# A change to a kernel

A Trainium2 kernel in raw Bass. Each change is traced through the code before it is run; then its result is given, and at the end why.

## The inputs

From the reference program:

~~~python
kernel_name = 'mk_seq_preln_d1_jaxref_r8_1a4e0c'
~~~

The reference program's inputs, by name, type and shape:

~~~text
L0_attn_x: float32 [1, 2048, 128]
L0_attn_W_spin: float32 [128, 128]
L0_attn_b_spin: float32 [128]
L0_attn_W_global: float32 [128, 128]
L0_attn_W_J: float32 [128, 128]
L0_attn_beta: float32 [1]
L0_ffn_w_ln1: float32 [128]
L0_ffn_Wq: float32 [128, 1024]
L0_ffn_Wkva: float32 [128, 48]
L0_ffn_Wkvb: float32 [16, 512]
L0_ffn_Wo: float32 [1024, 128]
L0_ffn_w_ln2: float32 [128]
L0_ffn_Wgate: float32 [128, 8]
L0_ffn_expert_bias: float32 [8]
L0_ffn_Wg: float32 [8, 128, 64]
L0_ffn_Wu: float32 [8, 128, 64]
L0_ffn_Wd: float32 [8, 64, 128]
L0_ffn_sWg: float32 [1, 128, 64]
L0_ffn_sWu: float32 [1, 128, 64]
L0_ffn_sWd: float32 [1, 64, 128]
~~~

## The kernel

This version passes the check below. Parts that the changes do not touch are left out, as marked.

~~~python
from contextlib import ExitStack
import concourse.bass as bass
from concourse import mybir
from concourse.alu_op_type import AluOpType as ALU
F32 = mybir.dt.float32
F32R = mybir.dt.float32r
U32 = mybir.dt.uint32
ACT = mybir.ActivationFunctionType
AX = mybir.AxisListType
P = 128
N = 2048
NB = N // P
GB = 4
NG = NB // GB
BANK = 512
H = 16
HG = 4
LAT = 16
ROPE = 32
NOPE = 32
KD = LAT + ROPE
VW = 32
EXPERT_BLOCKS = ((0, 4), (4, 4), (8, 4), (12, 3), (15, 1))
E = 8
EI = 64
EPS = 1e-5
BIG = 1e30
SCALE_A = 1.0 / float(P) ** 0.5
SCALE_B = 0.125
SLOTS = 16
AV_LAG = 3
Y_LAG = 2
PREP = 50
X_LAG = 8
ROW_LAG = 2
NM_LEAD = 6
ST_BANKS = (0, 1)
MX_BANKS = (2, 4, 5)
SB, MB = len(ST_BANKS), len(MX_BANKS)
def key_blocks(i):
    return [i] + list(range(i))
EARLY = 8
EMPTIES = {"lt": "dve", "xr": "act", "qp": "act", "tq": "act", "tk": "act", "nm": "act", "yt": "dve", "yn": "act", "yo": "dve",
           "hx": "act", "lg": "dve", "eg": "gate", "eu": "dve", "ec": "dve", "ed": "dve"}
def plan_layers():
    def project(i):
        return [("xr", i), ("qp", i, 0), ("qp", i, 1)]
    def stack(i):
        return [("tk", i)] + [("tq", i, g) for g in range(4)]
    def maxima(i):
        return [("mx", i, h, c) for h in range(H) for c in range(i // 4 + 1)]
    def experts(t):
        steps = [("hx", t), ("lg", t), ("eg", t, 0), ("lx", t), ("eu", t, 0), ("ra", t), ("rb", t), ("rt", t), ("eg", t, 1), ("eu", t, 1)]
        steps += [("eg", t, 2), ("eu", t, 2), ("ec", t, 0), ("eg", t, 3), ("eu", t, 3), ("ec", t, 1), ("eg", t, 4), ("eu", t, 4)]
        return steps + [("ec", t, 2), ("ec", t, 3), ("ed", t)]
    early = {}
    for n, steps in ((10, project(0)), (11, project(1) + stack(0)), (12, project(2) + stack(1)), (13, project(3) + stack(2))):
        for m, step in enumerate(steps):
            early[n, m] = step
    first, second = maxima(0), maxima(1)
    plan = []
    for n in range(NB // 2):
        plan += [("lf", n)] + first[2 * n:2 * n + 2]
    plan.append(("nr", 0))
    for n in range(NB // 2):
        plan += [("lf", NB // 2 + n)] + second[2 * n:2 * n + 2]
        if n == 1:
            plan.append(("nm", 0))
    plan += [("nr", 1), ("st", 0, 0, 0), ("nm", 1)]
    late = []
    slot = 0
    side = []
    for i in range(NB):
        tiles = [(g, j) for j in key_blocks(i) for g in range(4)]
        count = len(tiles)
        y_lag = min(Y_LAG, i + 1)
        by = max(1, count - NM_LEAD, count * 6 // 10)
        maxi = maxima(i + 1) if 1 <= i < NB - 1 else []
        if i < 2:
            maxi = maxima(2)[:H // 2] if i == 0 else maxima(2)[H // 2:]
        prep = (stack(i + 2) if 1 <= i < NB - 2 else []) + (project(i + 3) if 1 <= i < NB - 3 else [])
        prep_by = max(1, count * PREP // 100)
        starts = [first for first, _ in EXPERT_BLOCKS]
        if i in starts[1:]:
            t, start = starts.index(i) - 1, slot + AV_LAG + 4 * Y_LAG + X_LAG
            end = slot + 4 * sum(range(i + 1, i + 1 + EXPERT_BLOCKS[t + 1][1])) - 4
            steps = experts(t)
            side = [(start + (end - start) * n // len(steps), step) for n, step in enumerate(steps)]
        for n, (g, j) in enumerate(tiles):
            if slot > 0:
                plan.append(("st", i, g, j))
            if g == 3:
                wait = AV_LAG + (4 if j == i and i > 0 else 0)
                late.append((slot + wait, len(late), ("av", i, j)))
            if n == count - 1:
                for m, kind in enumerate(("yt", "yn", "yo")):
                    late.append((slot + AV_LAG + (m + 1) * y_lag, 99, (kind, i)))
            plan += [x[2] for x in sorted(late) if x[0] <= slot]
            late = [x for x in late if x[0] > slot]
            plan += maxi[min(n, by) * len(maxi) // by:min(n + 1, by) * len(maxi) // by]
            if n + 1 == by and maxi and i > 0:
                plan.append(("nr", i + 1))
            if n + 1 == min(by + ROW_LAG, count) and maxi and i > 0:
                plan.append(("nm", i + 1))
            plan += prep[min(n, prep_by) * len(prep) // prep_by:min(n + 1, prep_by) * len(prep) // prep_by]
            plan += [step for at, step in side if at == slot]
            if i == 0 and n == 1:
                plan += [("lt",), ("lh",)]
            if i == 8 and n == 24:
                plan.append(("ln",))
            if i == 8 and n == 31:
                plan.append(("ly",))
            slot += 1
    plan += [x[2] for x in sorted(late)] + experts(len(EXPERT_BLOCKS) - 1)
    spaced, gate, turns = [], None, 0
    for step in plan:
        turns += step[0] in EMPTIES
        if gate and (turns == 2 or step == ("eu",) + gate):
            spaced.append(("gc",) + gate)
            gate = None
        spaced.append(step)
        if gate and step[0] == "st":
            spaced.append(("gc",) + gate)
            gate = None
        if step[0] == "eg":
            gate, turns = step[1:], 0
    return early, spaced
def build(nc, x, w_spin, b_spin, w_global, w_j, beta, w_ln1, w_ln2, w_nope, w_all, w_kv, w_out,
          w_gate, e_bias, w_eg, w_eu, w_ed, w_sd, ident, future, iota, cos, sin, out):
    early, plan = plan_layers()
    turn, emptied, tally = {}, [], {"act": 0, "dve": 0, "gate": 0}
    all_steps = [early[at] for at in sorted(early)] + plan
    max_no, tile_no, av_no = {}, {}, {}
    for step in all_steps:
        if step[0] in EMPTIES:
            who = EMPTIES[step[0]]
            tally[who] += 1
            turn[step] = len(emptied)
            emptied.append((who, tally[who]))
        elif step[0] == "mx":
            max_no[step] = len(max_no)
        elif step[0] == "st":
            tile_no[step[1:]] = len(tile_no)
        elif step[0] == "av":
            av_no[step] = len(av_no)
    av_order = {}
    for _, i, j in av_no:
        av_order.setdefault(i, []).append(j)
    tile_keys = {n: key for key, n in tile_no.items()}
    def av_count(n):
        i, _, j = tile_keys[n]
        return av_no["av", i, j] + 1
    def chunk(i, c):
        k0, k1 = c * BANK, min((c + 1) * BANK, (i + 1) * P)
        return k0, k1, (i * P - k0 if k1 == (i + 1) * P else k1 - k0)
    ctx = ExitStack()
    with ctx:
        def sb(name, shape, dt=F32):
            return ctx.enter_context(nc.sbuf_tensor(name, shape, dt))
        def sem(name):
            return ctx.enter_context(nc.semaphore(name))
        psum = ctx.enter_context(nc.psum_tensor("psum", [P, 8, BANK], F32))
# ... lines 163 to 180 left out
        X = sb("X", [P, NB, P]); X1 = X; Y = sb("Y", [P, NB, P]); YR = sb("YR", [P, NB, P])
# ... lines 182 to 196 left out
        def take(count):
            nonlocal used
            used += count
            return region[:, used - count:used]
# ... lines 201 to 269 left out
        def tokens(t):
            return slice(t * BANK, (t + 1) * BANK)
        def group(t):
            return slice(t * GB, (t + 1) * GB)
        def expert_tokens(t):
            first, count = EXPERT_BLOCKS[t]
            return slice(first * P, (first + count) * P)
        def expert_blocks(t):
            first, count = EXPERT_BLOCKS[t]
            return slice(first, first + count)
        def bank4(b):
            return psum[:, b, :].rearrange("p (a c) -> p a c", a=GB)
        def misc(T):
            return psum[:, 7 if T < len(early) else 6 + (T - len(early)) % 2, :]
        def turn_before(T):
            E0 = len(early)
            return T - 1 if 0 < T < E0 else T - 2 if T >= E0 + 2 else None
        def wait_emptied(eng, T):
            who, count = emptied[T]
            eng.wait_ge({"act": act_emptied, "dve": dve_emptied, "gate": gate_copied}[who], count)
        HALVES = ((0, 1 + H // 2), (1 + H // 2, 1 + H))
        ROUTE_STEPS = 12
        @block.sync
        def _(sp):
            for t in range(NG):
                sp.dma_start(X[:, group(t), :], x_view[:, group(t), :]).then_inc(x_in[t], 16)
                if t == 0:
                    sp.dma_start(idn[:], ident).then_inc(idn_in, 16)
            for dst, src in first_loads:
                sp.dma_start(dst[:], src).then_inc(w_in, 16)
            for dst, src in later_loads:
                sp.dma_start(dst[:], src).then_inc(w2_in, 16)
            for step in plan:
                if step[0] == "nm":
                    i = step[1]
# ... lines 305 to 314 left out
        def _(pe):
            def transpose(dst, src):
                rows = src.shape[0]
                return nc.tensor.transpose(dst, src, idn[0:rows, 0:rows])
# ... lines 319 to 332 left out
            def spins_by_tokens(t):
                pe.wait_ge(s_ready, t + 1)
                if t < 2:
                    pe.wait_ge(xnT_ready, NG)
                else:
                    pe.wait_ge(st_ready, t - 1)
                for u in range(GB):
                    last = transpose(psum[:, 4 + t % 2, u * P:(u + 1) * P], sT[:, (GB * t + u) * P:(GB * t + u + 1) * P])
                last.then_inc(st_filled, 1)
            def absorb():
                pe.wait_ge(w2_in, W2)
                pe.wait_ge(kv_placed, 16)
                for k in range(4):
                    last = nc.tensor.matmul(psum[:, 6, k * 64:(k + 1) * 64], wnope[:, k, :], kv_diag[:, k, :], start=True, stop=True)
                last.then_inc(absorb_filled, 1)
                for k in range(4):
                    c = BANK // 2 + (k // 2) * P
                    last = nc.tensor.matmul(psum[64 * (k % 2):64 * (k % 2) + 64, 6, c:c + P], kv_diag[:, k, :],
                                            wout[:, k, :], start=True, stop=True)
                last.then_inc(absorb_filled, 1)
            def global_field():
                pe.wait_ge(mean_step, 3)
                pe.wait_ge(absorb_ready, 2)
                nc.tensor.matmul(psum[:, 6, 0:P], mean_b[:], wgl[:], start=True, stop=True).then_inc(gi_filled, 1)
            def energy(t):
                pe.wait_ge(s_ready, NG)
                if t >= 1:
                    pe.wait_ge(e_ready, t)
                nc.tensor.matmul(psum[:, 7, :], wj[:], sT[:, tokens(t)], start=True, stop=True).then_inc(e_filled, 1)
            def probs_transposed(n, k):
                pe.wait_ge(exp_done, 2 * n + 1 + k // 2)
                if 4 * n + k >= 2:
                    pe.wait_ge(pT_ready, 4 * n + k - 1)
                for m in range(4):
                    last = transpose(psum[:, 4 + k % 2, m * P:(m + 1) * P], prob[:, n % 2, (4 * k + m) * P:(4 * k + m + 1) * P])
                last.then_inc(pT_filled, 1)
            def local_field(t, m0, m1):
                pe.wait_ge(pT_ready, 16 * (t + 1))
                if t == 0 and m0 == 0:
                    pe.wait_ge(gi_ready, 1)
                if 1 <= t < NG - 1 and m0 == 0:
                    pe.wait_ge(z_ready, GB * t)
                for m in range(m0, m1):
                    last = nc.tensor.matmul(psum[:, 6 if t < NG - 1 else 3, :], s_tok[:, m, :], probT[:, t % 2, m, :],
                                            start=(m == 0), stop=(m == NB - 1))
                if m1 == NB:
                    last.then_inc(o_filled, 1)
            def local_field_by_tokens(t, dst):
                pe.wait_ge(oT_ready, t + 1)
                for u in range(GB):
                    last = transpose(dst[:, u * P:(u + 1) * P], oT[:, u * P:(u + 1) * P])
                last.then_inc(ot_filled if t < NG - 1 else filled, 1)
            def follow(step):
                kind, i = step[0], step[1] if len(step) > 1 else None
                T = turn.get(step)
                if T is not None and turn_before(T) is not None:
                    wait_emptied(pe, turn_before(T))
                if kind == "lf":
# ... lines 391 to 425 left out
                elif kind == "st":
                    _, _, g, j = step
                    n = tile_no[i, g, j]
                    if g == 0 and j == i:
                        pe.wait_ge(max_row_in, 16 * (i + 1))
                    if n >= SB:
# ... lines 432 to 437 left out
                elif kind == "av":
                    j = step[2]
                    first, final = j == av_order[i][0], j == av_order[i][-1]
                    if first:
                        pe.wait_ge(acc_emptied, i) if i >= 1 else pe.wait_ge(oT_ready, NG)
                    pe.wait_ge(tile_exp, tile_no[i, 3, j] + 1)
                    if j == i:
# ... lines 445 to 476 left out
                elif kind in ("eg", "eu"):
                    k, width = step[2], EXPERT_BLOCKS[i][1] * P
                    rows, es = (P, slice(2 * k, 2 * k + 2)) if k < 4 else (EI, slice(E, E + 1))
                    nc.tensor.matmul(misc(T)[0:rows, 0:width], (weg if kind == "eg" else weu)[:, es, :], xfT[:, expert_tokens(i)],
                                     start=True, stop=True).then_inc(filled, 1)
                elif kind == "ec":
# ... lines 483 to 487 left out
                elif kind == "ed":
                    wait_emptied(pe, turn["ec", i, 3])
                    pe.wait_ge(sd_half, 2)
                    for u in range(EXPERT_BLOCKS[i][1]):
                        for k in range(5):
                            rows = P if k < 4 else EI
                            last = nc.tensor.matmul(misc(T)[:, u * P:(u + 1) * P], hT[0:rows, k, u * P:(u + 1) * P],
                                                    wed[:, k, :] if k < 4 else wsd[:], start=(k == 0), stop=(k == 4))
                    last.then_inc(filled, 1)
            energy(0)
            spins_by_tokens(0)
            spins_by_tokens(1)
            for t in range(NG):
                for u in range(GB):
                    n = GB * t + u
                    pe.wait_ge(e_ready, t + 1)
                    for half in range(2):
                        if n >= 1:
                            pe.wait_ge(exp_done, 2 * n - 1 + half)
                        for c in (2 * half, 2 * half + 1):
                            last = nc.tensor.matmul(psum[:, c, :], eT[:, t % 2, u * P:(u + 1) * P], sT[:, tokens(c)], start=True, stop=True)
                        last.then_inc(sc_filled, 1)
                    if n == 0:
                        spins_by_tokens(2)
                        spins_by_tokens(3)
                        absorb()
                        pe.wait_ge(st_ready, NG)
                        pe.wait_ge(idr_ready, 1)
                    if n == 1:
                        global_field()
                    if u == 1 and t < NG - 1:
                        energy(t + 1)
                    if t >= 2 and u == 0:
                        local_field_by_tokens(t - 2, psum[:, 6, :])
                    for m in range(EARLY):
                        if m < 4 and n >= 1:
                            probs_transposed(n - 1, m)
                        if m >= 4 and t >= 1:
                            local_field(t - 1, 4 * u + m - 4, 4 * u + m - 3)
                        if (n, m) in early:
                            pe.wait_ge(e_ready, NG)
                            follow(early[n, m])
            for k in range(4):
                probs_transposed(NB - 1, k)
                if k == 1:
                    local_field_by_tokens(NG - 2, psum[:, 6, :])
            pe.wait_ge(exp_done, 2 * NB)
            pe.wait_ge(pT_ready, 4 * NB)
            pe.wait_ge(oT_ready, NG - 1)
            pe.wait_ge(z_ready, GB * (NG - 1))
            pe.wait_ge(const_set, 3)
            pe.wait_ge(k_one_set, 1)
            for step in plan:
                follow(step)
        @block.scalar
        def _(act):
            act.wait_ge(w_in, W1)
            for t in range(NG):
                act.wait_ge(xnT_filled, t + 1)
                nc.scalar.copy(xnT[:, tokens(t)], psum[:, 4 + t % 2, :]).then_inc(xnT_ready, 1)
            for t in range(NG):
                act.wait_ge(s_filled, t + 1)
                nc.scalar.activation(sT[:, tokens(t)], psum[:, 6 + t % 2, :], ACT.Identity, bias=bsp[:],
                                     accum_out=mean_parts[:, t:t + 1]).then_inc(s_ready, 1)
            def absorb():
                act.wait_ge(w2_in, W2)
                act.wait_ge(absorb_filled, 2)
                nc.scalar.copy(wall[:, 1:H + 1, 0:LAT], psum[:, 6, 0:H * LAT].rearrange("p (h r) -> p h r", h=H)).then_inc(absorb_ready, 1)
                nc.scalar.copy(wvo[:], psum[:, 6, BANK // 2:BANK].rearrange("p (k c) -> p k c", k=2)).then_inc(absorb_ready, 1)
            def energy(t):
                act.wait_ge(e_filled, t + 1)
                nc.scalar.mul(eT[:, t % 2, :], psum[:, 7, :], SCALE_A).then_inc(e_ready, 1)
            def probs_transposed(n, k):
                t, u = n // GB, n % GB
                if u == 0 and k == 0 and t >= 2:
                    act.wait_ge(o_filled, t - 1)
                act.wait_ge(pT_filled, 4 * n + k + 1)
                nc.scalar.copy(probT[:, t % 2, 4 * k:4 * k + 4, u * P:(u + 1) * P], bank4(4 + k % 2)).then_inc(pT_ready, 1)
            def field_tanh(t):
                wait_emptied(act, turn["lt",]) if t == NG - 1 else act.wait_ge(z_ready, GB * (t + 1))
                if t >= 1:
                    act.wait_ge(x1_ready, t)
                nc.scalar.activation(th[:], z[:], ACT.Tanh, scale=bet[:]).then_inc(th_ready, 1)
            def follow(step):
                kind, i = step[0], step[1] if len(step) > 1 else None
                T = turn.get(step)
                if T is not None and emptied[T][0] in ("act", "gate"):
                    act.wait_ge(filled, T + 1)
                if kind == "lh":
                    field_tanh(NG - 1)
                elif kind == "xr":
                    nc.scalar.activation(xrT[:, i % 2, :], misc(T)[:, 0:P], ACT.Copy, scale=ln1[:]).then_inc(act_emptied, 1)
                elif kind == "qp":
                    h0, h1 = HALVES[step[2]]
                    if i >= 1:
                        act.wait_ge(q_high, 4 * (i - 1) + 2 * step[2] + 2)
                    nc.scalar.copy(raw[:, h0:h1, :], misc(T)[:, 0:(h1 - h0) * KD].rearrange("p (h d) -> p h d", d=KD)).then_inc(act_emptied, 1)
                elif kind == "tk":
                    nc.scalar.copy(kT[0:2 * KD, 0, i * P:(i + 1) * P], misc(T)[0:2 * KD, 0:P])
                    nc.scalar.copy(kT[0:2 * KD, 1, i * P:(i + 1) * P], misc(T)[0:2 * KD, P:2 * P]).then_inc(act_emptied, 1)
                elif kind == "tq":
                    g = step[2]
                    nc.scalar.copy(qT[0:2 * KD, i % 3, g * BANK:(g + 1) * BANK], misc(T)[0:2 * KD, :]).then_inc(act_emptied, 1)
                elif kind == "nm":
                    if i >= 1:
                        act.wait_ge(max_row_in, 16 * i)
                    nc.scalar.copy(neg_maxT[:, :], misc(T)[0:H, 0:P]).then_inc(act_emptied, 1)
                elif kind == "st":
                    n = tile_no[step[1:]]
                    act.wait_ge(tile_filled, n + 1)
                    if n >= SLOTS:
                        act.wait_ge(av_done, av_count(n - SLOTS))
                    nc.scalar.activation(pb[:, n % SLOTS, :], psum[:, ST_BANKS[n % SB], :], ACT.Exp, scale=SCALE_B).then_inc(tile_exp, 1)
                elif kind == "av" and step[2] == av_order[i][-1]:
                    act.wait_ge(av_done, av_no[step] + 1)
                    if i >= 1:
                        act.wait_ge(filled, turn["yt", i - 1] + 1)
                    nc.scalar.copy(acc_s, psum[:, 3, :]).then_inc(acc_emptied, 1)
                elif kind == "yn":
                    nc.scalar.copy(yT[:], misc(T)[:, 0:2 * P].rearrange("p (k c) -> p k c", k=2)).then_inc(act_emptied, 1)
                elif kind == "hx":
                    nc.scalar.activation(xfT[:, expert_tokens(i)], misc(T)[:, 0:EXPERT_BLOCKS[i][1] * P], ACT.Copy, scale=ln2[:]).then_inc(act_emptied, 1)
                elif kind == "lx":
                    g = expert_blocks(i)
                    act.wait_ge(route, ROUTE_STEPS * i + 2)
                    nc.scalar.activation(pe_[:, g, :], lshift[:, g, :], ACT.Exp).then_inc(lexp_ready, 1)
                elif kind == "eg":
                    rows, width = P if step[2] < 4 else EI, EXPERT_BLOCKS[i][1] * P
                    if 5 * i + step[2] >= 1:
                        act.wait_ge(ga_done, 5 * i + step[2])
                    nc.scalar.activation(tg[0:rows, 0:width], misc(T)[0:rows, 0:width], ACT.Tanh, scale=0.5)
                elif kind == "gc":
                    rows, width = P if step[2] < 4 else EI, EXPERT_BLOCKS[i][1] * P
                    nc.scalar.copy(gs[0:rows, 0:width], misc(turn["eg", i, step[2]])[0:rows, 0:width]).then_inc(gate_copied, 1)
            energy(0)
            for t in range(NG):
                act.wait_ge(st_filled, t + 1)
                nc.scalar.copy(s_tok[:, group(t), :], bank4(4 + t % 2)).then_inc(st_ready, 1)
            for t in range(NG):
                for u in range(GB):
                    n = GB * t + u
                    if u == 1 and t < NG - 1:
                        energy(t + 1)
                    for m in range(4):
                        if n >= 1:
                            probs_transposed(n - 1, m)
                        if (n, m) in early:
                            follow(early[n, m])
                    act.wait_ge(bias_ready, n + 1)
                    for half in range(2):
                        nc.scalar.activation(prob[:, n % 2, half * N // 2:(half + 1) * N // 2], psum[:, 2 * half:2 * half + 2, :], ACT.Exp,
                                             bias=nbias[:, n:n + 1], accum_out=rsum2[:, n, half:half + 1]).then_inc(exp_done, 1)
                    for m in range(4, EARLY):
                        if (n, m) in early:
                            follow(early[n, m])
                    if n == 0:
                        absorb()
                    if t >= 2 and u == 0:
                        field_tanh(t - 2)
            for k in range(4):
                probs_transposed(NB - 1, k)
            field_tanh(NG - 2)
            for step in plan:
                follow(step)
        @block.vector
        def _(dve):
# ... lines 654 to 677 left out
            def mean_of_s():
                dve.wait_ge(s_ready, NG)
                nc.vector.tensor_reduce(mean_sum[:], mean_parts[:], AX.X, ALU.add).then_inc(mean_step, 1)
                dve.wait_ge(mean_step, 1)
                nc.vector.tensor_scalar(mean_sum[:], mean_sum[:], 1.0 / N, None, ALU.mult).then_inc(mean_step, 1)
                dve.wait_ge(mean_step, 2)
                nc.vector.tensor_copy(mean_b[:], mean_sum[:].to_broadcast([P, P])).then_inc(mean_step, 1)
            def field_sums(t):
                dve.wait_ge(o_filled, t + 1)
                if t >= 1:
                    dve.wait_ge(ot_filled, t)
                nc.vector.tensor_copy(oT, psum[:, 6 if t < NG - 1 else 3, :]).then_inc(oT_ready, 1)
            def field(t, by_tokens):
                dve.wait_ge(exp_done, 2 * GB * (t + 1))
                nc.vector.tensor_reduce(rsum[:, group(t)], rsum2[:, group(t), :], AX.X, ALU.add).then_inc(rden_ready, 1)
                dve.wait_ge(rden_ready, 2 * t + 1)
                nc.vector.reciprocal(rden[:, group(t)], rsum[:, group(t)]).then_inc(rden_ready, 1)
                dve.wait_ge(rden_ready, 2 * t + 2)
                dve.wait_ge(sg_ready, NG)
                if t >= 1:
                    dve.wait_ge(th_ready, t)
                for u in range(GB):
                    b = GB * t + u
                    last = nc.vector.scalar_tensor_tensor(z[:, u * P:(u + 1) * P], by_tokens[:, u * P:(u + 1) * P], rden[:, b:b + 1],
                                                          sg[:, b, :], ALU.mult, ALU.add)
                    if t < NG - 1 or u < GB - 1:
                        last.then_inc(z_ready, 1)
                return last
            def norm1(t):
                dve.wait_ge(x1_ready, t + 1)
                for b in range(GB * t, GB * t + GB):
                    nc.vector.bn_stats(stats1[:, b, :], X1[:, b, :]).then_inc(y_stats, 1)
                for b in range(GB * t, GB * t + GB):
                    dve.wait_ge(y_stats, b + 1)
                    nc.vector.bn_aggr(mom1[:, b, :], stats1[:, b, :]).then_inc(y_mom, 1)
            def norm1_out(t):
                dve.wait_ge(y_pool, 5 * t + 2)
                dve.wait_ge(y_mom, GB * (t + 1))
                for b in range(GB * t, GB * t + GB):
                    nc.vector.tensor_scalar(Y[:, b, :], X1[:, b, :], mom1[:, b, 0:1], rs1[:, b:b + 1], ALU.subtract, ALU.mult).then_inc(y_ready, 1)
            for n in range(NB):
                t, u = n // GB, n % GB
                for half in range(2):
                    dve.wait_ge(sc_filled, 2 * n + half + 1)
                    nc.vector.tensor_reduce(hmax[:, n, half:half + 1], psum[:, 2 * half:2 * half + 2, :], AX.XY, ALU.max).then_inc(max_found, 1)
                dve.wait_ge(max_found, 2 * n + 2)
                nc.vector.tensor_scalar(nbias[:, n:n + 1], hmax[:, n, 0:1], hmax[:, n, 1:2], -1.0, ALU.max, ALU.mult).then_inc(bias_ready, 1)
                if n == 0:
                    mean_of_s()
                if n == 1:
                    dve.wait_ge(gi_filled, 1)
                    nc.vector.tensor_copy(gi[:], psum[:, 6, 0:P]).then_inc(gi_ready, 1)
                if t >= 1 and u == 3:
                    field_sums(t - 1)
                if t >= 2 and u == 0:
                    dve.wait_ge(ot_filled, t - 1)
                    field(t - 2, psum[:, 6, :])
                if t >= 2 and u == 1:
                    norm1(t - 2)
                    norm1_out(t - 2)
            dve.wait_ge(ot_filled, NG - 1)
            field(NG - 2, psum[:, 6, :])
            norm1(NG - 2)
            norm1_out(NG - 2)
            route_steps = []
            def route_step(ins):
                ins.then_inc(route, 1)
                route_steps.append(ins)
                dve.wait_ge(route, len(route_steps))
            mask_marks = []
            for step in plan:
                kind, i = step[0], step[1] if len(step) > 1 else None
                T = turn.get(step)
                if kind == "lf" and i == NB - 1:
                    field_sums(NG - 1)
                elif kind == "lt":
                    dve.wait_ge(filled, T + 1)
                    field(NG - 1, misc(T)).then_inc(dve_emptied, 1)
                elif kind == "ln":
                    norm1(NG - 1)
                elif kind == "ly":
                    norm1_out(NG - 1)
                elif kind == "mx":
                    _, _, h, c = step
                    m = max_no[step]
                    k0, k1, diag = chunk(i, c)
                    dve.wait_ge(max_filled, m + 1)
                    if i >= 2:
                        dve.wait_ge(neg_max_ready, i - 1)
                    scores = psum[:, MX_BANKS[m % MB], :]
                    if diag > 0:
                        last = nc.vector.tensor_reduce(part_max[:, i % 2, h, c:c + 1], scores[:, 0:diag], AX.X, ALU.max)
                    if diag < k1 - k0:
                        if len(mask_marks) >= 2:
                            dve.wait_ge(max_emptied, mask_marks[-2])
                        spot = c + 1 if diag > 0 else c
                        last = nc.vector.tensor_tensor_reduce(out=masked[len(mask_marks) % 2][:], in0=scores[:, diag:k1 - k0], in1=fut[:], scale=1.0, scalar=-BIG,
                                                              op0=ALU.add, op1=ALU.max, accum_out=part_max[:, i % 2, h, spot:spot + 1])
                        mask_marks.append(m + 1)
                    last.then_inc(max_emptied, 1)
                elif kind == "nr":
                    spots = i // 4 + (2 if i % 4 else 1)
                    dve.wait_ge(max_emptied, max_no["mx", i, H - 1, i // 4] + 1)
                    if i >= 1:
                        dve.wait_ge(filled, turn["nm", i - 1] + 1)
                    nc.vector.tensor_reduce(neg_max[:, :], part_max[:, i % 2, :, 0:spots], AX.X, ALU.max, negate=True).then_inc(neg_max_ready, 1)
                elif kind == "yt":
                    src = misc(T)[:, :].rearrange("p (m g d) -> p m g d", m=HG, g=4)
                    dve.wait_ge(filled, T + 1)
                    if i >= 1:
                        dve.wait_ge(filled, turn["yn", i - 1] + 1)
                        wait_emptied(dve, turn["yt", i - 1])
                    nc.vector.reciprocal(yden, src[:, :, :, LAT]).then_inc(yden_ready, 1)
                    dve.wait_ge(yden_ready, i + 1)
                    nc.vector.tensor_tensor(ynorm.rearrange("p (g m) d -> p m g d", g=4), src[:, :, :, 0:LAT],
                                            yden.unsqueeze(3).to_broadcast([P, HG, 4, LAT]), ALU.mult).then_inc(dve_emptied, 1)
                elif kind == "yo":
                    dve.wait_ge(filled, T + 1)
# ... lines 796 to 800 left out
                elif kind == "lg":
# ... lines 802 to 805 left out
                    wait_emptied(dve, T)
                    route_step(nc.vector.tensor_reduce(lmax[:, g], logit[:, g, :], AX.X, ALU.max))
                    route_step(nc.vector.tensor_tensor(lshift[:, g, :], logit[:, g, :], lmax[:, g].unsqueeze(2).to_broadcast([P, count, E]), ALU.subtract))
                elif kind in ("ra", "rb", "rt"):
                    g, (first, count) = expert_blocks(i), EXPERT_BLOCKS[i]
                    iota_b = iot[:].unsqueeze(1).to_broadcast([P, count, E])
                if kind == "ra":
                    dve.wait_ge(lexp_ready, i + 1)
                    for b in range(first, first + count):
                        last = nc.vector.max(top[:, b, :], pe_[:, b, :])
                    route_step(last)
                    for b in range(first, first + count):
# ... lines 818 to 830 left out
                elif kind == "eu":
                    k, width = step[2], EXPERT_BLOCKS[i][1] * P
                    rows = P if k < 4 else EI
                    wait_emptied(dve, turn["eg", i, k])
                    if 5 * i + k >= 1:
                        wait_emptied(dve, turn["eu", (5 * i + k - 1) // 5, (5 * i + k - 1) % 5])
                    nc.vector.scalar_tensor_tensor(ga[0:rows, 0:width], tg[0:rows, 0:width], 1.0, gs[0:rows, 0:width], ALU.add, ALU.mult).then_inc(ga_done, 1)
                    dve.wait_ge(ga_done, 5 * i + k + 1)
                    dve.wait_ge(filled, T + 1)
                    if i >= 1 and k == 0:
                        dve.wait_ge(filled, turn["ed", i - 1] + 1)
                    nc.vector.tensor_tensor(hT[0:rows, k, 0:width], ga[0:rows, 0:width], misc(T)[0:rows, 0:width], ALU.mult).then_inc(dve_emptied, 1)
                elif kind == "ec":
                    k, width = step[2], EXPERT_BLOCKS[i][1] * P
                    wait_emptied(dve, turn["eu", i, k])
                    dve.wait_ge(filled, T + 1)
                    nc.vector.tensor_tensor(hT[:, k, 0:width], hT[:, k, 0:width], misc(T)[:, 0:width], ALU.mult).then_inc(dve_emptied, 1)
                elif kind == "ed":
                    count = EXPERT_BLOCKS[i][1]
                    dve.wait_ge(filled, T + 1)
                    dve.wait_ge(x1h_ready, i + 1)
                    if i >= 1:
                        dve.wait_ge(out_done[i - 1], 16)
                    nc.vector.tensor_tensor(res[:, 0:count * P].rearrange("p (b c) -> p b c", b=count),
                                            misc(T)[:, 0:count * P].rearrange("p (b c) -> p b c", b=count),
                                            x1h[:, expert_blocks(i), :], ALU.add).then_inc(dve_emptied, 1)
        @block.gpsimd
        def _(pool):
            nc.gpsimd.memset(half_neg[:], -0.5).then_inc(const_set, 1)
            nc.gpsimd.memset(val[:], 0.0).then_inc(const_set, 1)
            pool.wait_ge(const_set, 2)
            nc.gpsimd.memset(val[:, :, LAT:LAT + 1], 1.0).then_inc(const_set, 1)
            nc.gpsimd.memset(kv_diag[:], 0.0).then_inc(kv_zero, 1)
            for t in range(NG):
                g = group(t)
                pool.wait_ge(x_mom, GB * (t + 1))
                nc.gpsimd.tensor_scalar(var_e[:, g], mom[:, g, 1], EPS, None, ALU.add).then_inc(x_var, 1)
                pool.wait_ge(x_var, t + 1)
                nc.gpsimd.tensor_tensor(rstd[:, g], var_e[:, g], half_neg[:, g], ALU.pow).then_inc(x_rstd, 1)
            pool.wait_ge(gi_ready, 1)
            for t in range(NG):
                nc.gpsimd.tensor_tensor(sg[:, group(t), :], s_tok[:, group(t), :], gi[:].unsqueeze(1).to_broadcast([P, GB, P]), ALU.add).then_inc(sg_ready, 1)
            def norm1(t):
                g = group(t)
                pool.wait_ge(th_ready, t + 1)
                nc.gpsimd.tensor_tensor(X1[:, g, :], X[:, g, :], th[:].rearrange("p (b c) -> p b c", b=GB), ALU.add).then_inc(x1_ready, 1)
                pool.wait_ge(y_mom, GB * (t + 1))
                nc.gpsimd.tensor_scalar(ve1[:, g], mom1[:, g, 1], EPS, None, ALU.add).then_inc(y_pool, 1)
                pool.wait_ge(y_pool, 5 * t + 1)
                nc.gpsimd.tensor_tensor(rs1[:, g], ve1[:, g], half_neg[:, 0:GB], ALU.pow).then_inc(y_pool, 1)
                pool.wait_ge(y_pool, 5 * t + 2)
                nc.gpsimd.tensor_tensor(sq1[:, g], rs1[:, g], rs1[:, g], ALU.mult).then_inc(y_pool, 1)
                pool.wait_ge(y_pool, 5 * t + 3)
                nc.gpsimd.tensor_tensor(ms1[:, g], sq1[:, g], mom1[:, g, 1], ALU.mult).then_inc(y_pool, 1)
                pool.wait_ge(y_pool, 5 * t + 4)
                nc.gpsimd.tensor_scalar(me1[:, g], ms1[:, g], EPS, None, ALU.add).then_inc(y_pool, 1)
                pool.wait_ge(y_pool, 5 * t + 5)
                nc.gpsimd.tensor_tensor(rr1[:, g], me1[:, g], half_neg[:, 0:GB], ALU.pow).then_inc(y_rms, 1)
                pool.wait_ge(y_rms, t + 1)
                pool.wait_ge(y_ready, GB * (t + 1))
                for b in range(GB * t, GB * t + GB):
                    nc.gpsimd.tensor_scalar(YR[:, b, :], Y[:, b, :], rr1[:, b:b + 1], None, ALU.mult).then_inc(yr_ready, 1)
            def follow(step):
                kind, i = step[0], step[1] if len(step) > 1 else None
                if kind == "ln":
                    norm1(NG - 1)
                elif kind == "qp":
                    mid = LAT + ROPE // 2
                    h0, h1 = HALVES[step[2]]
                    done = 2 * i + step[2]
                    part, turned = raw[:, h0:h1, :], rot[:, h0:h1, :]
                    high, low = qs[:, h0:h1, 0, :], qs[:, h0:h1, 1, :]
                    table = lambda values: values.to_broadcast([P, h1 - h0, values.shape[2]])
                    wait_emptied(pool, turn[step])
                    if i >= 1:
                        pool.wait_ge(filled, turn["tq", i - 1, 2 * step[2] + 1] + 1)
                    nc.gpsimd.tensor_tensor(turned[:, :, 0:ROPE // 2], part[:, :, mid:KD], table(sn[:, i:i + 1, 0:ROPE // 2]), ALU.mult).then_inc(rotated, 1)
                    nc.gpsimd.tensor_tensor(turned[:, :, ROPE // 2:ROPE], part[:, :, LAT:mid], table(sn[:, i:i + 1, ROPE // 2:ROPE]), ALU.mult).then_inc(rotated, 1)
                    pool.wait_ge(rotated, 4 * done + 2)
                    nc.gpsimd.tensor_tensor(part[:, :, LAT:KD], part[:, :, LAT:KD], table(cs[:, i:i + 1, :]), ALU.mult).then_inc(rotated, 1)
                    pool.wait_ge(rotated, 4 * done + 3)
                    nc.gpsimd.tensor_tensor(part[:, :, LAT:KD], part[:, :, LAT:KD], turned, ALU.add).then_inc(rotated, 1)
                    pool.wait_ge(rotated, 4 * done + 4)
                    nc.gpsimd.tensor_scalar(high, part, 1.0, None, ALU.mult).then_inc(q_high, 1)
                    pool.wait_ge(q_high, 2 * done + 1)
                    if h0 == 0:
                        nc.gpsimd.tensor_copy(val[:, i, 0:LAT], part[:, 0, 0:LAT])
                    nc.gpsimd.tensor_tensor(low, part, high.bitcast(F32), ALU.subtract).then_inc(q_high, 1)
                    pool.wait_ge(q_high, 2 * done + 2)
                    if h0 == 0:
                        nc.gpsimd.tensor_scalar(ks[:, :, 0, :], qs[:, 0, :, :].bitcast(F32), 1.0, None, ALU.mult)
                        nc.gpsimd.tensor_scalar(ks[:, :, 1, :], qs[:, 0, :, :].bitcast(F32), 1.0, None, ALU.mult).then_inc(q_split, 1)
                elif kind == "st" and step[3] == i:
                    g = step[2]
                    n = tile_no[i, g, i]
                    pool.wait_ge(tile_exp, n + 1)
                    tile = pb[:, n % SLOTS, :].rearrange("p (h q) -> p h q", h=HG)
                    nc.gpsimd.affine_select(out=tile, in_=tile, compare_op=ALU.is_ge, fill=0.0, base=0,
                                            pattern=[[0, HG], [1, P]], channel_multiplier=-1).then_inc(tile_masked, 1)
                elif kind == "yo" and i + 1 in [first + count for first, count in EXPERT_BLOCKS]:
                    t = [first + count for first, count in EXPERT_BLOCKS].index(i + 1)
                    g = expert_blocks(t)
                    pool.wait_ge(h_mom, i + 1)
                    nc.gpsimd.tensor_tensor(ms2[:, g], mom2[:, g, 0], mom2[:, g, 0], ALU.mult).then_inc(h_pool, 1)
                    pool.wait_ge(h_pool, 4 * t + 1)
                    nc.gpsimd.tensor_tensor(ms2[:, g], ms2[:, g], mom2[:, g, 1], ALU.add).then_inc(h_pool, 1)
                    pool.wait_ge(h_pool, 4 * t + 2)
                    nc.gpsimd.tensor_scalar(ms2[:, g], ms2[:, g], EPS, None, ALU.add).then_inc(h_pool, 1)
                    pool.wait_ge(h_pool, 4 * t + 3)
                    nc.gpsimd.tensor_tensor(r2[:, g], ms2[:, g], half_neg[:, g], ALU.pow).then_inc(h_pool, 1)
                    pool.wait_ge(h_pool, 4 * t + 4)
                    for b in range(EXPERT_BLOCKS[t][0], i + 1):
                        nc.gpsimd.tensor_scalar(xn2[:, b, :], hid[:, b, :], r2[:, b:b + 1], None, ALU.mult).then_inc(xn2_ready, 1)
                    nc.gpsimd.tensor_tensor(x1h[:, g, :], X1[:, g, :], hid[:, g, :], ALU.add).then_inc(x1h_ready, 1)
                elif kind == "rt":
                    g, count = expert_blocks(i), EXPERT_BLOCKS[i][1]
                    pool.wait_ge(route, ROUTE_STEPS * (i + 1))
                    if i >= 1:
                        pool.wait_ge(filled, turn["ec", i - 1, 3] + 1)
                    wide = comb_b[:, 0:count, :].rearrange("p b (e n) -> p (b e) n", e=E)
                    narrow = comb[:, g, :].rearrange("p b e -> p (b e)").unsqueeze(2).to_broadcast([P, count * E, EI])
                    nc.gpsimd.tensor_copy(wide, narrow).then_inc(comb_ready, 1)
            for n in range(2 * GB, NB):
                if n % GB == 1:
                    norm1(n // GB - 2)
                for m in range(EARLY):
                    if (n, m) in early:
                        follow(early[n, m])
            norm1(NG - 2)
            for step in plan:
                follow(step)
_OUT = [((1, 2048, 128), "float32")]
def kernel(**inputs):
    import numpy as _np
    import concourse.bacc as _bacc
    from concourse import mybir as _mybir
    from concourse.bass_utils import run_bass_kernel_spmd as _run
    a = {k: _np.asarray(v) for k, v in inputs.items()}
    wq = a["L0_ffn_Wq"].reshape(P, H, 64)
    wkva = a["L0_ffn_Wkva"]
    pairs_first = _np.concatenate([_np.arange(0, ROPE, 2), _np.arange(1, ROPE, 2)])
    w_all = _np.zeros((P, H + 1, KD), _np.float32)
    w_all[:, 1:, LAT:] = wq[:, :, NOPE + pairs_first]
    w_all[:, 0, :LAT] = wkva[:, :LAT]
    w_all[:, 0, LAT:] = wkva[:, LAT + pairs_first]
    by_quarter = lambda w: w.reshape(4, P, -1).transpose(1, 0, 2)
    w_nope = by_quarter(wq[:, :, :NOPE].transpose(1, 2, 0).reshape(H * NOPE, P))
    w_kv = by_quarter(a["L0_ffn_Wkvb"].T)
    w_out = by_quarter(a["L0_ffn_Wo"].reshape(H, 64, P)[:, :NOPE].reshape(H * NOPE, P))
    with_shared = lambda w, s: _np.concatenate([w, s]).transpose(1, 0, 2)
    freqs = (_np.float32(1.0) / _np.float32(100000.0) ** (_np.arange(0, ROPE, 2, dtype=_np.float32) / _np.float32(ROPE))).astype(_np.float32)
    ang = _np.outer(_np.arange(N, dtype=_np.float32), freqs).astype(_np.float32)
    c, s = _np.cos(ang), _np.sin(ang)
    by_block = lambda t: t.reshape(NB, P, ROPE).transpose(1, 0, 2)
    cos = by_block(_np.concatenate([c, c], 1))
    sin = by_block(_np.concatenate([-s, s], 1))
    column = lambda v: v.reshape(P, 1)
    arrays = {
        "x": a["L0_attn_x"].reshape(N, P),
        "w_spin": a["L0_attn_W_spin"].T, "b_spin": column(a["L0_attn_b_spin"]), "w_global": a["L0_attn_W_global"].T,
        "w_j": a["L0_attn_W_J"].T, "beta": _np.broadcast_to(a["L0_attn_beta"], (P, 1)),
        "w_ln1": column(a["L0_ffn_w_ln1"]), "w_ln2": column(a["L0_ffn_w_ln2"]),
        "w_nope": w_nope, "w_all": w_all, "w_kv": w_kv, "w_out": w_out,
        "w_gate": a["L0_ffn_Wgate"], "e_bias": _np.broadcast_to(a["L0_ffn_expert_bias"], (P, E)),
        "w_eg": with_shared(a["L0_ffn_Wg"], a["L0_ffn_sWg"]), "w_eu": with_shared(a["L0_ffn_Wu"], a["L0_ffn_sWu"]),
# ... lines 996 to 1001 left out
    for name, v in arrays.items():
        v = _np.ascontiguousarray(v)
        maps[f"in_{name}"] = v
        args.append(nc.dram_tensor(f"in_{name}", v.shape, _mybir.dt.from_np(v.dtype), kind="ExternalInput").ap())
    args.append(nc.dram_tensor("out_0", (N, P), _mybir.dt.float32, kind="ExternalOutput").ap())
# ... lines 1007 to 1010 left out
~~~

## The check

Each version is built for the chip and then run in the instruction-level simulator with its race detector on. The run must end, and the outputs must be finite and agree with the reference within bounds. A version can fail by a data race, a semaphore race, a deadlock, NaN or inf, wrong values, a read of memory that it has not written, or a refusal by the build. The simulator fills memory that was never written with NaN and refuses most reads of bytes that still belong to an earlier tile.

## Change 1, to the kernel above

~~~diff
--- before.py
+++ after.py
@@ -39,7 +39,8 @@
 SB, MB = len(ST_BANKS), len(MX_BANKS)
 def key_blocks(i):
     return [i] + list(range(i))
-EARLY = 8
+EARLY = 9
+NORM_AT = {(3, 3): [("ln", 2)], (3, 7): [("ly", 2)], (8, 24): [("ln", 3)], (8, 31): [("ly", 3)]}
 EMPTIES = {"lt": "dve", "xr": "act", "qp": "act", "tq": "act", "tk": "act", "nm": "act", "yt": "dve", "yn": "act", "yo": "dve",
            "hx": "act", "lg": "dve", "eg": "gate", "eu": "dve", "ec": "dve", "ed": "dve"}
 def plan_layers():
@@ -54,9 +55,11 @@
         steps += [("eg", t, 2), ("eu", t, 2), ("ec", t, 0), ("eg", t, 3), ("eu", t, 3), ("ec", t, 1), ("eg", t, 4), ("eu", t, 4)]
         return steps + [("ec", t, 2), ("ec", t, 3), ("ed", t)]
     early = {}
-    for n, steps in ((10, project(0)), (11, project(1) + stack(0)), (12, project(2) + stack(1)), (13, project(3) + stack(2))):
-        for m, step in enumerate(steps):
-            early[n, m] = step
+    for i in range(4):
+        for m, step in enumerate(project(i)):
+            early[i + 10, m] = step
+        for m, step in enumerate(stack(i) if i < 3 else []):
+            early[i + 11, m + 4] = step
     first, second = maxima(0), maxima(1)
     plan = []
     for n in range(NB // 2):
@@ -74,7 +77,7 @@
         tiles = [(g, j) for j in key_blocks(i) for g in range(4)]
         count = len(tiles)
         y_lag = min(Y_LAG, i + 1)
-        by = max(1, count - NM_LEAD, count * 6 // 10)
+        by = max(count - NM_LEAD, count * 4 // 10) if i > 0 else count
         maxi = maxima(i + 1) if 1 <= i < NB - 1 else []
         if i < 2:
             maxi = maxima(2)[:H // 2] if i == 0 else maxima(2)[H // 2:]
@@ -106,10 +109,7 @@
             plan += [step for at, step in side if at == slot]
             if i == 0 and n == 1:
                 plan += [("lt",), ("lh",)]
-            if i == 8 and n == 24:
-                plan.append(("ln",))
-            if i == 8 and n == 31:
-                plan.append(("ly",))
+            plan += NORM_AT.get((i, n), [])
             slot += 1
     plan += [x[2] for x in sorted(late)] + experts(len(EXPERT_BLOCKS) - 1)
     spaced, gate, turns = [], None, 0
@@ -522,7 +522,7 @@
                     for m in range(EARLY):
                         if m < 4 and n >= 1:
                             probs_transposed(n - 1, m)
-                        if m >= 4 and t >= 1:
+                        if 4 <= m < 8 and t >= 1:
                             local_field(t - 1, 4 * u + m - 4, 4 * u + m - 3)
                         if (n, m) in early:
                             pe.wait_ge(e_ready, NG)
@@ -737,8 +737,6 @@
                     norm1_out(t - 2)
             dve.wait_ge(ot_filled, NG - 1)
             field(NG - 2, psum[:, 6, :])
-            norm1(NG - 2)
-            norm1_out(NG - 2)
             route_steps = []
             def route_step(ins):
                 ins.then_inc(route, 1)
@@ -754,9 +752,9 @@
                     dve.wait_ge(filled, T + 1)
                     field(NG - 1, misc(T)).then_inc(dve_emptied, 1)
                 elif kind == "ln":
-                    norm1(NG - 1)
+                    norm1(i)
                 elif kind == "ly":
-                    norm1_out(NG - 1)
+                    norm1_out(i)
                 elif kind == "mx":
                     _, _, h, c = step
                     m = max_no[step]
@@ -893,7 +891,7 @@
             def follow(step):
                 kind, i = step[0], step[1] if len(step) > 1 else None
                 if kind == "ln":
-                    norm1(NG - 1)
+                    norm1(i)
                 elif kind == "qp":
                     mid = LAT + ROPE // 2
                     h0, h1 = HALVES[step[2]]
@@ -956,7 +954,6 @@
                 for m in range(EARLY):
                     if (n, m) in early:
                         follow(early[n, m])
-            norm1(NG - 2)
             for step in plan:
                 follow(step)
 _OUT = [((1, 2048, 128), "float32")]
~~~

### Trace

1. The hunks in order.
 - `EARLY` goes from 8 to 9, and a table `NORM_AT` places ("ln", 2), ("ly", 2), ("ln", 3), ("ly", 3).
 - The `early` dict keeps `project(i)` at n = i+10, m 0..2, and moves `stack(i)` to n = i+11, m 4..8. It touches bank 7, qT, kT and act_emptied.
 - `by` changes the pace of `mx`, `nr` and `nm`: MX_BANKS, part_max, neg_max.
 - The two `if i == 8` appends become a table lookup.
 - The PE guard becomes `4 <= m < 8` for `local_field`.
 - DVE loses `norm1(NG - 2)` and `norm1_out(NG - 2)` before the plan. Its `ln` and `ly` now take `i`.
 - Pool's `ln` takes `i`, and Pool loses `norm1(NG - 2)` before the plan. This touches X1, th, Y, YR, x1_ready, y_mom, y_pool, y_rms, y_ready, yr_ready.

2. Early order. Before, sorted keys gave P0; P1, S0; P2, S1; P3, S2. Now they give (10,0..2) P0; (11,0..2) P1; (11,4..8) S0; (12,0..2) P2; (12,4..8) S1; (13,0..2) P3; (13,4..8) S2. The turn numbers come out identical: 3+8+8+8 = 27 steps, all emptied by ACT. `misc(T)` stays in bank 7 for T < 27. `energy(t+1)` uses bank 7 at n = 1, 5, 9, all before n = 10, so that bank is unaffected.

3. Does moving `tk` from m = 3 to m = 4 stall anything at n = 11? On ACT, m 0..3 come before the exps of block n, and `range(4, EARLY)` comes after them. ACT's exps wait `bias_ready` 12, which DVE derives from `sc_filled` 23 and 24. PE issues those score matmuls at the head of n = 11, before any early step. PE at m = 5 then waits for ACT's `tk` copy, which follows the exps. At n = 12 the same holds, with ACT's `field_tanh(1)` only after m = 8. No cycle arises here. Every engine's loop reaches m = 8 through `EARLY`.

4. PE at m = 8 without the new guard would call `local_field(t-1, 4u+4, 4u+5)`. `4 <= m < 8` keeps m0 at 4u..4u+3, so each group still runs m 0..15 once.

5. Pace of maxima. i = 0: by = 4, eight `mx` steps over four slots. i = 1: count 8, by = max(2, 3) = 3. `nr` 2 falls at n = 2 and `nm` 2 at n = 4, both before i = 2's tiles. i = 15 has no maxima. For i = 2, count 12, by = max(6, 4) = 6, so `mx` 3 runs over n 0..5; its inputs come from stack(3), which sits in i = 1's prep. `nr` waits `max_emptied` for its last `mx` on DVE itself. The order of `mx`, `nr`, `nm` is preserved.

6. Now the moved norm of group 2. On Pool, `x1_ready` is incremented only in `norm1(t)`: `nc.gpsimd.tensor_tensor(X1[:, g, :], X..., th...).then_inc(x1_ready, 1)`. The calls on Pool in order are n = 9: norm1(0); n = 13: norm1(1); then, in the plan, ("ln", 2) at (i, n) = (3, 3) and ("ln", 3) at (8, 24). When Pool enters the plan, x1_ready tops out at 2. Before the change it would have reached 3 there.

7. Who waits for x1_ready 3 before (3, 3)? ACT, in `field_tanh(t)`: `if t >= 1: act.wait_ge(x1_ready, t)`. This guards `th`, which Pool's addition for group t-1 must have read. The plan appends ("lt",), ("lh",) at i == 0, n == 1, and ACT's `lh` calls `field_tanh(NG - 1)`, that is t = 3. ACT therefore waits x1_ready >= 3 in slot 1.

8. Can Pool still reach ("ln", 2) with ACT held there? Pool follows the same plan. The plan puts ("st", 0, 0, 0) before slot 0, then ("st", 0, 1, 0) at slot 1, followed by `lt`, `lh`, then ("st", 0, 2, 0) at slot 2. For each diagonal tile Pool executes `pool.wait_ge(tile_exp, n + 1)`. ACT's activations for tiles 0 and 1 precede `lh`, giving tile_exp = 2. For tile n = 2 Pool needs tile_exp >= 3. The only printed increment is ACT's `st` activation, which for tile 2 stands after `lh` in ACT's program.

9. Is the wait really in front on ACT? `act.wait_ge` sits on ACT's own stream, and that stream runs its waits in program order. So ACT cannot pass `lh`. Pool holds at tile_exp 3 with ("ln", 2) still ahead of it, by slot 4+8+12+3 = 27. ACT waits on Pool (x1_ready 2, needs 3), and Pool waits on ACT (tile_exp 2, needs 3). The cycle closes with no timing element.

10. Could another increment lift x1_ready? DVE's `norm1(t)` waits `x1_ready, t + 1`, matching exactly one increment per Pool `norm1`. Some DVE and PE lines are left out, but that numbering leaves no room for another source. ACT's block is printed whole, as is Pool's, so both queues' orders are certain.

11. Does anything stop earlier? `field_tanh(NG - 2)` on ACT before the plan waits x1_ready 2 and z_ready 12; norm1(1) on Pool gives 2, from y_ready 8 by DVE at n = 13. `field(2)` on DVE waits th_ready 2, available. `lt` on DVE waits th_ready 3, given by `field_tanh(2)`. All reach the plan, and execution arrives at `lh`.

12. Remaining place: between (3,3) and (3,7) Pool would sit in norm1(2) waiting y_ready 12 from `ly`. The masks of i = 3 (n 0..3) come ahead of `ln` in the plan, and qp(6, ·) at n = 6, 7 is first needed on PE by stack(6) in i = 4. That stretch would be sound, as would YR of block 8, first projected in i = 5. It is never reached.

13. Weighing: the early reshuffle, the pacing and the guard hold. The moved Pool `norm1(2)` leaves ACT's `lh` wait on x1_ready 3 behind a Pool wait on tile_exp 3. This happens on every schedule, before any output is stored. The forecast is a deadlock in the plan's first slots.

Verdict before the run: it deadlocks (chance of passing: 2 in 100).

### Result

The version deadlocked.

~~~text
DeadlockException: Deadlock detected!
simulate(): machine quiescent with 27 timeline(s) still parked — deadlock:
  core 0 I-1132: parked on SemWait { wait: SyncWait { sync_type: semaphore, id: 158, ant_name: Some("tile_exp"), wait_mode: sem_ge_imm, wait_value: Some(3), wait_reg: None }, receive_overhead_ns: 29 }
  core 0 I-12209: parked on SemWait { wait: SyncWait { sync_type: semaphore, id: 158, ant_name: Some("tile_exp"), wait_mode: sem_ge_imm, wait_value: Some(3), wait_reg: None }, receive_overhead_ns: 35 }
  core 0 I-6626: parked on SemWait { wait: SyncWait { sync_type: semaphore, id: 144, ant_name: Some("x1_ready"), wait_mode: sem_ge_imm, wait_value: Some(3), wait_reg: None }, receive_overhead_ns: 8 }
[cut]
~~~

## Trying a fix

Step 8, with steps 6 and 7, found this. The message's `x1_ready` 3 is ACT's wait in `lh`; one `tile_exp` 3 is Pool's mask of tile 2, the other likely PE's, in left-out lines. The list is cut. Group 2's X1 addition must precede the plan.

~~~diff
--- before.py
+++ after.py
@@ -869,8 +869,12 @@
             for t in range(NG):
                 nc.gpsimd.tensor_tensor(sg[:, group(t), :], s_tok[:, group(t), :], gi[:].unsqueeze(1).to_broadcast([P, GB, P]), ALU.add).then_inc(sg_ready, 1)
-            def norm1(t):
+            def add_field(t):
                 g = group(t)
                 pool.wait_ge(th_ready, t + 1)
                 nc.gpsimd.tensor_tensor(X1[:, g, :], X[:, g, :], th[:].rearrange("p (b c) -> p b c", b=GB), ALU.add).then_inc(x1_ready, 1)
+            def norm1(t):
+                g = group(t)
+                if t != NG - 2:
+                    add_field(t)
                 pool.wait_ge(y_mom, GB * (t + 1))
                 nc.gpsimd.tensor_scalar(ve1[:, g], mom1[:, g, 1], EPS, None, ALU.add).then_inc(y_pool, 1)
@@ -955,4 +959,5 @@
                     if (n, m) in early:
                         follow(early[n, m])
+            add_field(NG - 2)
             for step in plan:
                 follow(step)
~~~

Pool raises `x1_ready` to 3 before the plan, needing only `th_ready` 3, which ACT gives before its own plan. `lh` then passes, and the statistics and norm of group 2 stay at (3, 3) and (3, 7). The `x1_ready` total stays 4, in group order, with no new memory. The remaining risk is a fault hidden behind the deadlock in the repaced maxima or in left-out waits and aliases; the printed order shows none, so a pass is likely. Chance of passing: 86 in 100.

The patched version passed the check.

The run confirms that, with group 2's addition before the plan, the build and the simulated run pass; the patched version was not run on a chip. It cures the fault and keeps group 2's statistics and norm at ("ln", 2) and ("ly", 2). It gives up only the later place of that addition. The try's "must precede the plan" is too strict: to break this cycle the addition need only stand before Pool's wait for tile 2. PE as the second `tile_exp` waiter was a guess at left-out lines. The pacing and early reshuffle passed together with it, not alone.

## Why change 1 failed

The deciding rule comes from the code: each engine's stream stops at its own wait, and here the increment that each of the two engines needs lies behind the other engine's wait, so no schedule lets the program end. A chip would hang too (not run); the Trainium skill's page on debugging hangs lists unsatisfiable semaphore waits as a cause.

Before the change, Pool's call `norm1(NG - 2)` ahead of the plan protected these lines: its addition came before Pool's first wait on a tile of the plan.

The trace in hindsight. The forecast was right, by the true cause, and steps 6 to 9 decided it. One false detail is in step 11: "norm1(1) on Pool gives 2, from y_ready 8". That increment belongs to the first instruction of `norm1(1)`, whose own wait is `th_ready` 2; `y_ready` 8 gates the later YR writes. The outcome is unaffected. Slot 27 and the 27 early turns recount correctly. The failing run stops before step 12's stretch; the patched version keeps ("ln", 2) and ("ly", 2) there and passed.

To carry over. When a block is moved later in one engine's stream, list every semaphore it increments and find each waiter placed between the old and new positions. Then check whether, in the same stretch, the moving engine waits, directly or through other engines, for something that comes after that wait in the waiter's stream.
